# A change to a kernel

A Trainium2 kernel in raw Bass. Each change is traced through the code before it is run; then its result is given, and at the end why.

## The inputs

The reference program's inputs, by name, type and shape:

~~~text
r_user_features: int32 [512, 1]
r_candidate_features: int32 [512, 1]
r_recent_features: int32 [512, 50]
L0_rec_user_emb: float32 [12500, 128]
L0_rec_cand_emb: float32 [2500, 128]
L0_rec_recent_emb: float32 [50, 2500, 128]
L0_rec_gru_W_ih: float32 [384, 128]
L0_rec_gru_W_hh: float32 [384, 128]
L0_rec_gru_b_ih: float32 [384]
L0_rec_gru_b_hh: float32 [384]
L0_rec_att_W1: float32 [512, 32]
L0_rec_att_b1: float32 [32]
L0_rec_att_a1: float32 []
L0_rec_att_W2: float32 [32, 32]
L0_rec_att_b2: float32 [32]
L0_rec_att_a2: float32 []
L0_rec_att_W3: float32 [32, 1]
L0_rec_att_b3: float32 [1]
L0_rec_aug_Wr: float32 [256, 128]
L0_rec_aug_br: float32 [128]
L0_rec_aug_Wu: float32 [256, 128]
L0_rec_aug_bu: float32 [128]
L0_rec_aug_Wh: float32 [256, 128]
L0_rec_aug_bh: float32 [128]
L0_rec_dnn_W1: float32 [384, 128]
L0_rec_dnn_b1: float32 [128]
L0_rec_bn1_g: float32 [128]
L0_rec_bn1_b: float32 [128]
L0_rec_dnn_a1: float32 []
L0_rec_dnn_W2: float32 [128, 64]
L0_rec_dnn_b2: float32 [64]
L0_rec_bn2_g: float32 [64]
L0_rec_bn2_b: float32 [64]
L0_rec_dnn_a2: float32 []
L0_rec_dnn_W3: float32 [64, 1]
L0_rec_dnn_b3: float32 [1]
~~~

## The kernel

This version passes the check below. Lines that stand in the diff are not repeated here, as marked.

~~~python
import concourse.bass as bass
from concourse import mybir
from contextlib import ExitStack
B = 512
P = 128
NC = B // P
T = 50
CANDS = 2500
USERS = 12500
H2 = 64
A = 32
G = P // A
LAG = 5
FIRST = LAG + 1
RING = 8
AHEAD = 4
LOOPS = (T - FIRST - AHEAD) // RING
EPS = 1e-5
(IH_R, IH_Z, IH_N, HH_R, HH_Z, HH_N, AUG_R, AUG_U, AUG_H, DNN_B1, BN1_G, BN1_B, ATT_B1, ATT_B2,
# ... lines 20 to 26 stand in the diff
    fp32r = mybir.dt.float32r
    i32 = mybir.dt.int32
    ALU = mybir.AluOpType
    ACT = mybir.ActivationFunctionType
    with ExitStack() as ctx:
        def sb(name, shape, dt=fp32):
            return ctx.enter_context(nc.sbuf_tensor(name, shape, dt))
        def sem(name):
            return ctx.enter_context(nc.semaphore(name))
        w = sb("w", [P, WEIGHTS, P])
        w_hi = sb("w_hi", [P, SPLIT, P], fp32r)
        w_lo = sb("w_lo", [P, SPLIT, P], fp32r)
        sm = sb("sm", [P, SMALL])
        bias_r = sb("bias_r", [P, 1])
        bias_z = sb("bias_z", [P, 1])
        w1 = sb("w1", [P, 4, A])
        w1_hs = sb("w1_hs", [P, A])
        w1_c = sb("w1_c", [P, G, A])
        w2_diag = sb("w2_diag", [P, P])
        w3_diag = sb("w3_diag", [P, G])
        d2 = sb("d2", [P, H2])
        d3 = sb("d3", [H2, 1])
        identity = sb("identity", [P, P])
        idx_raw = sb("idx_raw", [P, T + 2, NC], i32)
        idx_off = sb("idx_off", [P, T + 2, NC], i32)
        idx_neg = sb("idx_neg", [P, T + 2, NC])
        idx_flt = sb("idx_flt", [P, T + 2, NC])
        idx_all = sb("idx_all", [P, T + 2, NC], i32)
        idx_now = sb("idx_now", [P, AHEAD, NC], i32)
        fix_raw = sb("fix_raw", [P, 2, NC], i32)
        fix_neg = sb("fix_neg", [P, 2, NC])
        fix_flt = sb("fix_flt", [P, 2, NC])
        fix_idx = sb("fix_idx", [P, 2, NC], i32)
        rows = sb("rows", [P, RING, NC, P])
        fix_rows = sb("fix_rows", [P, 2, NC, P])
        x_hi = sb("x_hi", [P, 2, B], fp32r)
        x_lo = sb("x_lo", [P, 2, B], fp32r)
        user_t = sb("user_t", [P, B])
        cand_t = sb("cand_t", [P, B])
        h = sb("h", [P, RING, B])
        h_hi = sb("h_hi", [P, RING, B], fp32r)
        h_lo = sb("h_lo", [P, RING, B], fp32r)
        r = sb("r", [P, B])
        z = sb("z", [P, B])
        rhn = sb("rhn", [P, B])
        n_pre = sb("n_pre", [P, B])
        n = sb("n", [P, B])
        zh = sb("zh", [P, B])
        zn = sb("zn", [P, B])
        hc = sb("hc", [P, G, B])
        att_c = sb("att_c", [P, B])
        att_v1 = sb("att_v1", [P, B])
        att_n1 = sb("att_n1", [P, B])
        att_o1 = sb("att_o1", [P, B])
        att_v2 = sb("att_v2", [P, B])
        att_n2 = sb("att_n2", [P, B])
        att_o2 = sb("att_o2", [P, B])
        score = sb("score", [G, B])
# ... lines 85 to 90 stand in the diff
        rh = sb("rh", [P, B])
        hhat = sb("hhat", [P, B])
        keep = sb("keep", [P, B])
        take = sb("take", [P, B])
        dx = sb("dx", [P, B])
        dy = sb("dy", [P, B])
        dn = sb("dn", [P, B])
        dz1 = sb("dz1", [P, B])
        dz2 = sb("dz2", [H2, B])
        stats = sb("stats", [P, 6])
        aggr = sb("aggr", [P, 2])
        var_eps = sb("var_eps", [P, 1])
        std = sb("std", [P, 1])
        rstd = sb("rstd", [P, 1])
        gain = sb("gain", [P, 1])
        mgain = sb("mgain", [P, 1])
        shift = sb("shift", [P, 1])
        y = sb("y", [1, B])
# ... lines 109 to 115 stand in the diff
        idx_step, idx_ready, idx_copied = map(sem, ("idx_step", "idx_ready", "idx_copied"))
        gathered = [sem(f"gathered{s}") for s in range(RING)]
        fix_gathered = sem("fix_gathered")
        setup_step, w_ready, states_zeroed = map(sem, ("setup_step", "w_ready", "states_zeroed"))
        fix_turned, fix_copied, cand_done, att_c_ready = map(
            sem, ("fix_turned", "fix_copied", "cand_done", "att_c_ready"))
        x_turned, x_hi_ready, x_lo_ready = map(sem, ("x_turned", "x_hi_ready", "x_lo_ready"))
        nx_done, r_done, nh_done, z_done = map(sem, ("nx_done", "r_done", "nh_done", "z_done"))
        r_ready, z_ready, n_ready = map(sem, ("r_ready", "z_ready", "n_ready"))
        rhn_ready, n_pre_ready, zh_ready, zn_ready = map(sem, ("rhn_ready", "n_pre_ready", "zh_ready", "zn_ready"))
        h_ready, h_hi_ready, h_lo_ready, hc_ready = map(sem, ("h_ready", "h_hi_ready", "h_lo_ready", "hc_ready"))
# ... lines 127 to 137 stand in the diff
            return sm[0:parts, c:c + 1]
        def exists(i, k):
            return 0 <= RING * i + k < T if isinstance(i, int) else True
        def count(eng, semaphore, value):
            if not isinstance(value, int) or value > 0:
                eng.wait_ge(semaphore, value)
        def ends_group(i, k):
            return exists(i, k) and (k % G == G - 1 or (isinstance(i, int) and RING * i + k == T - 1))
        def group(i, k):
            return (RING // G) * i + k // G
        def run(eng, step):
            for k in range(FIRST):
                step(0, k)
            with eng.Fori(0, LOOPS) as i:
                for k in range(FIRST, FIRST + RING):
                    step(i, k)
            for k in range(FIRST, T + LAG - RING * LOOPS):
                step(LOOPS, k)
        block = ctx.enter_context(nc.Block())
        @block.sync
        def _(sp):
            sp.dma_start(idx_raw[:, 0:T, :], recent_idx).then_inc(idx_loaded, 16)
            sp.dma_start(fix_raw[:, 0, :], user_idx).then_inc(idx_loaded, 16)
            sp.dma_start(fix_raw[:, 1, :], cand_idx).then_inc(idx_loaded, 16)
            sp.dma_start(w[:, 0:SPLIT, :], weights[:, 0:SPLIT, :]).then_inc(w_loaded, 16)
            sp.dma_start(sm[:], small).then_inc(small_loaded, 16)
            sp.dma_start(w[:, SPLIT:WEIGHTS, :], weights[:, SPLIT:WEIGHTS, :]).then_inc(w_loaded, 16)
            sp.dma_start(w1[:], att_w1).then_inc(att_loaded, 16)
            sp.dma_start(d2[:], dnn_w2).then_inc(dnn_loaded, 16)
            sp.dma_start(d3[:], dnn_w3).then_inc(dnn_loaded, 16)
            sp.wait_ge(diag_cleared, 2)
            for j in range(G):
                block_j = slice(A * j, A * (j + 1))
                sp.dma_start(w2_diag[block_j, block_j], att_w2).then_inc(att_loaded, 16)
# ... lines 172 to 183 stand in the diff
        @block.gpsimd
        def _(pool):
            nc.gpsimd.iota(idx_off[:], pattern=[[CANDS, T + 2], [0, NC]], base=0,
                           channel_multiplier=0).then_inc(offsets_made, 1)
            nc.gpsimd.memset(identity[:], 0.0).then_inc(identity_step, 1)
            pool.wait_ge(identity_step, 1)
            nc.gpsimd.affine_select(out=identity[:], in_=identity[:], compare_op=ALU.not_equal, fill=1.0,
                                    base=0, pattern=[[-1, P]], channel_multiplier=1).then_inc(identity_step, 1)
            def place_indices(i, k):
                if not (isinstance(i, int) and RING * i + k == 0):
                    pool.wait_ge(gathered[(k - 1) % RING], 16 * NC * (i + (k - 1) // RING + 1))
# ... lines 195 to 202 stand in the diff
                        .then_inc(gathered[k % RING], 16)
            pool.wait_ge(idx_ready, 1)
            place_indices(0, 0)
            gather(0, 0)
            for f, table in enumerate((user_emb, cand_emb)):
                for c in range(NC):
                    nc.gpsimd.indirect_dma_start(
                        fix_rows[:, f, c, :], None, table,
                        bass.IndirectOffsetOnAxis(ap=fix_idx[:, f, c:c + 1], axis=0)).then_inc(fix_gathered, 16)
            for k in range(1, AHEAD):
                gather(0, k)
            place_indices(0, AHEAD)
# ... lines 215 to 231 stand in the diff
                    pool.wait_ge(h_ready, t + 1)
# ... lines 233 to 282 stand in the diff
                nc.scalar.activation(std[0:parts], var_eps[0:parts], ACT.Sqrt).then_inc(std_ready, 1)
        @block.vector
        def _(dve):
            nc.vector.memset(w2_diag[:], 0.0).then_inc(diag_cleared, 1)
            nc.vector.memset(w3_diag[:], 0.0).then_inc(diag_cleared, 1)
            for state in (h, h_hi, h_lo):
# ... lines 289 to 294 stand in the diff
            def idx_op(ins):
                nonlocal steps
                steps += 1
                ins.then_inc(idx_step, 1)
                dve.wait_ge(idx_step, steps)
            idx_op(nc.vector.tensor_scalar(idx_neg[:, 0:T, :], idx_raw[:, 0:T, :], 0.0, float(CANDS), ALU.is_lt, ALU.mult))
            idx_op(nc.vector.tensor_tensor(idx_flt[:, 0:T, :], idx_raw[:, 0:T, :], idx_neg[:, 0:T, :], ALU.add))
            idx_op(nc.vector.tensor_scalar(idx_flt[:, 0:T, :], idx_flt[:, 0:T, :], 0.0, float(CANDS - 1), ALU.max, ALU.min))
            for f, size in enumerate((USERS, CANDS)):
                idx_op(nc.vector.tensor_scalar(fix_neg[:, f, :], fix_raw[:, f, :], 0.0, float(size), ALU.is_lt, ALU.mult))
                idx_op(nc.vector.tensor_tensor(fix_flt[:, f, :], fix_raw[:, f, :], fix_neg[:, f, :], ALU.add))
                idx_op(nc.vector.tensor_scalar(fix_idx[:, f, :], fix_flt[:, f, :], 0.0, float(size - 1), ALU.max, ALU.min))
            dve.wait_ge(offsets_made, 1)
            nc.vector.tensor_tensor(idx_all[:, 0:T, :], idx_flt[:, 0:T, :], idx_off[:, 0:T, :], ALU.add)\
                .then_inc(idx_ready, 1)
            dve.wait_ge(w_loaded, 32)
            nc.vector.tensor_copy(w_hi[:], w[:, 0:SPLIT, :]).then_inc(setup_step, 1)
            dve.wait_ge(setup_step, 1)
            nc.vector.tensor_tensor(w_lo[:], w[:, 0:SPLIT, :], w_hi[:].bitcast(fp32), ALU.subtract).then_inc(w_ready, 1)
            dve.wait_ge(small_loaded, 16)
            nc.vector.tensor_tensor(bias_r[:], col(IH_R), col(HH_R), ALU.add).then_inc(w_ready, 1)
            nc.vector.tensor_tensor(bias_z[:], col(IH_Z), col(HH_Z), ALU.add).then_inc(w_ready, 1)
            dve.wait_ge(att_loaded, 16 * (1 + 2 * G))
            nc.vector.tensor_tensor(w1_hs[:], w1[:, 0, :], w1[:, 2, :], ALU.add).then_inc(w_ready, 1)
# ... lines 319 to 328 stand in the diff
            def step(i, k):
                t = RING * i + k
                gru, aug = exists(i, k), exists(i, k - LAG)
                slot = k % RING
# ... lines 333 to 339 stand in the diff
                    nc.vector.scalar_tensor_tensor(out=att_o1[:], in0=att_v1[:], scalar=0.0, in1=att_n1[:],
                                                   op0=ALU.max, op1=ALU.add).then_inc(o1_ready, 1)
                if gru:
                    dve.wait_ge(nh_done, t + 1)
                    dve.wait_ge(r_ready, t + 1)
                    nc.vector.scalar_tensor_tensor(out=rhn[:], in0=ps_nh[:], scalar=col(HH_N), in1=r[:],
                                                   op0=ALU.add, op1=ALU.mult).then_inc(rhn_ready, 1)
                    dve.wait_ge(nx_done, t + 1)
                    dve.wait_ge(rhn_ready, t + 1)
                    nc.vector.tensor_tensor(n_pre[:], ps_nx[:], rhn[:], ALU.add).then_inc(n_pre_ready, 1)
                if aug:
                    s = t - LAG
                    old = ah[:, (k - LAG - 1) % 2, :]
                    dve.wait_ge(ar_ready, s + 1)
                    count(dve, ah_ready, s)
                    nc.vector.tensor_tensor(rh[:], ar[:], old, ALU.mult).then_inc(rh_ready, 1)
                if gru:
                    dve.wait_ge(n_ready, t + 1)
                    nc.vector.scalar_tensor_tensor(out=zn[:], in0=z[:], scalar=1.0, in1=n[:],
                                                   op0=ALU.subtract, op1=ALU.mult).then_inc(zn_ready, 1)
# ... lines 360 to 367 stand in the diff
                if ends_group(i, k - 1):
                    dve.wait_ge(v2_ready, g + 1)
                    nc.vector.tensor_scalar(att_n2[:], att_v2[:], 0.0, col(ATT_A2), ALU.min, ALU.mult).then_inc(n2_ready, 1)
# ... lines 371 to 378 stand in the diff
                                                   op0=ALU.subtract, op1=ALU.mult).then_inc(keep_ready, 1)
                    dve.wait_ge(hhat_ready, s + 1)
                    nc.vector.tensor_tensor(take[:], su[:], hhat[:], ALU.mult).then_inc(take_ready, 1)
# ... lines 382 to 387 stand in the diff
                nonlocal done
                done += 1
                ins.then_inc(dnn_step, 1)
                dve.wait_ge(dnn_step, done)
            for layer, (parts, ps, made, b, g_, b_, a, dst) in enumerate((
                    (P, ps_r, dnn1_done, DNN_B1, BN1_G, BN1_B, DNN_A1, dz1),
                    (H2, ps_z, dnn2_done, DNN_B2, BN2_G, BN2_B, DNN_A2, dz2))):
                on = slice(0, parts)
                dve.wait_ge(made, 1)
                link(nc.vector.tensor_scalar(dx[on], ps[on], col(b, parts), None, ALU.add))
                link(nc.vector.bn_stats(stats[on], dx[on]))
                link(nc.vector.bn_aggr(aggr[on], stats[on]))
                nc.vector.tensor_scalar(var_eps[on], aggr[on, 1:2], EPS, None, ALU.add).then_inc(var_ready, 1)
                dve.wait_ge(std_ready, layer + 1)
                link(nc.vector.reciprocal(rstd[on], std[on]))
                link(nc.vector.tensor_tensor(gain[on], rstd[on], col(g_, parts), ALU.mult))
                link(nc.vector.tensor_tensor(mgain[on], aggr[on, 0:1], gain[on], ALU.mult))
                link(nc.vector.tensor_tensor(shift[on], col(b_, parts), mgain[on], ALU.subtract))
                link(nc.vector.tensor_scalar(dy[on], dx[on], gain[on], shift[on], ALU.mult, ALU.add))
                link(nc.vector.tensor_scalar(dn[on], dy[on], 0.0, col(a, parts), ALU.min, ALU.mult))
                link(nc.vector.scalar_tensor_tensor(out=dst[on], in0=dy[on], scalar=0.0, in1=dn[on],
                                                    op0=ALU.max, op1=ALU.add))
            dve.wait_ge(dnn3_done, 1)
            nc.vector.tensor_scalar(y[:], ps_nx[0:1, :], col(DNN_B3, 1), None, ALU.add).then_inc(y_ready, 1)
        @block.tensor
        def _(pe):
# ... lines 414 to 420 stand in the diff
                turn(rows[:, k % RING], x_turned)
            def exact(ps, block_, hi, lo, start, stop):
# ... lines 423 to 435 stand in the diff
                exact(ps_z, W_IZ, hi, lo, True, False)
            pe.wait_ge(identity_step, 2)
            pe.wait_ge(fix_gathered, 16 * 2 * NC)
            turn(fix_rows[:, 0], fix_turned)
# ... lines 440 to 455 stand in the diff
                    hi, lo = h_hi[:, prev, :], h_lo[:, prev, :]
                    count(pe, h_hi_ready, t)
                    mm(ps_r[:], w_hi[:, W_HR, :], hi, start=False, stop=False)
                    mm(ps_r[:], w_lo[:, W_HR, :], hi, start=False, stop=False)
                    count(pe, rhn_ready, t)
                    mm(ps_nh[:], w_hi[:, W_HN, :], hi, start=True, stop=False)
                    mm(ps_nh[:], w_lo[:, W_HN, :], hi, start=False, stop=False)
                    count(pe, h_lo_ready, t)
                    mm(ps_r[:], w_hi[:, W_HR, :], lo, start=False, stop=True).then_inc(r_done, 1)
# ... lines 465 to 516 stand in the diff
            mm(ps_r[:], w[:, W_DU, :], user_t[:], start=True, stop=False)
            mm(ps_r[:], w[:, W_DC, :], cand_t[:], start=False, stop=False)
            pe.wait_ge(ah_ready, T)
            mm(ps_r[:], w[:, W_DH, :], ah[:, (T - 1) % 2, :], start=False, stop=True).then_inc(dnn1_done, 1)
            pe.wait_ge(dnn_loaded, 32)
            pe.wait_ge(dnn_step, 10)
            mm(ps_z[0:H2, :], d2[:], dz1[:], start=True, stop=True).then_inc(dnn2_done, 1)
            pe.wait_ge(dnn_step, 20)
            mm(ps_nx[0:1, :], d3[:], dz2[:], start=True, stop=True).then_inc(dnn3_done, 1)
def kernel(**inputs):
    import numpy as np
    import concourse.bacc as bacc
    from concourse.bass_utils import run_bass_kernel_spmd
    x = {name.replace("L0_rec_", ""): np.asarray(a) for name, a in inputs.items()}
    def rows_of(a, n):
        return a.reshape(n, P, a.shape[1]).transpose(1, 0, 2)
    def chunks(idx):
        return np.ascontiguousarray(idx.reshape(NC, P, -1).transpose(1, 2, 0))
    ih, hh = rows_of(x["gru_W_ih"], 3), rows_of(x["gru_W_hh"], 3)
    wr, wu, wh = (rows_of(x[k], 2) for k in ("aug_Wr", "aug_Wu", "aug_Wh"))
    dnn = rows_of(x["dnn_W1"], 3)
    weights = np.empty((P, WEIGHTS, P), np.float32)
    for block, a in ((W_IR, ih[:, 0].T), (W_IZ, ih[:, 1].T), (W_IN, ih[:, 2].T),
                     (W_HR, hh[:, 0].T), (W_HZ, hh[:, 1].T), (W_HN, hh[:, 2].T),
                     (W_ARX, wr[:, 0]), (W_ARH, wr[:, 1]), (W_AUX, wu[:, 0]), (W_AUH, wu[:, 1]),
                     (W_AHH, wh[:, 0]), (W_AHX, wh[:, 1]), (W_DU, dnn[:, 0]), (W_DC, dnn[:, 1]), (W_DH, dnn[:, 2])):
        weights[:, block] = a
    small = np.zeros((P, SMALL), np.float32)
    for c, a in ((IH_R, x["gru_b_ih"][0:P]), (IH_Z, x["gru_b_ih"][P:2 * P]), (IH_N, x["gru_b_ih"][2 * P:]),
                 (HH_R, x["gru_b_hh"][0:P]), (HH_Z, x["gru_b_hh"][P:2 * P]), (HH_N, x["gru_b_hh"][2 * P:]),
                 (AUG_R, x["aug_br"]), (AUG_U, x["aug_bu"]), (AUG_H, x["aug_bh"]),
                 (DNN_B1, x["dnn_b1"]), (BN1_G, x["bn1_g"]), (BN1_B, x["bn1_b"]),
                 (ATT_B1, np.tile(x["att_b1"], G)), (ATT_B2, np.tile(x["att_b2"], G)),
                 (DNN_B2, x["dnn_b2"]), (BN2_G, x["bn2_g"]), (BN2_B, x["bn2_b"])):
        small[0:a.shape[0], c] = a
    for c, name in ((ATT_A1, "att_a1"), (ATT_A2, "att_a2"), (DNN_A1, "dnn_a1"), (DNN_A2, "dnn_a2"),
                    (ATT_B3, "att_b3"), (DNN_B3, "dnn_b3")):
        small[:, c] = x[name].reshape(())
    arrays = {
        "recent_idx": chunks(x["r_recent_features"]),
        "user_idx": chunks(x["r_user_features"])[:, 0],
        "cand_idx": chunks(x["r_candidate_features"])[:, 0],
        "user_emb": x["user_emb"],
        "cand_emb": x["cand_emb"],
        "recent_emb": x["recent_emb"].reshape(T * CANDS, P),
        "weights": weights,
        "small": small,
        "att_w1": rows_of(x["att_W1"], 4),
        "att_w2": x["att_W2"],
        "att_w3": x["att_W3"],
        "dnn_w2": x["dnn_W2"],
        "dnn_w3": x["dnn_W3"],
    }
    arrays = {name: np.ascontiguousarray(a) for name, a in arrays.items()}
    nc = bacc.Bacc("TRN2", target_bir_lowering=False, num_devices=1)
    aps = {name: nc.dram_tensor(name, a.shape, mybir.dt.from_np(a.dtype), kind="ExternalInput").ap()
           for name, a in arrays.items()}
    out = nc.dram_tensor("out", (1, B), mybir.dt.float32, kind="ExternalOutput").ap()
    recommender(nc, **aps, out=out)
    result = run_bass_kernel_spmd(nc, [arrays], core_ids=[0])
    return result.results[0]["out"].reshape(B, 1)
~~~

## The check

Each version is built for the chip and then run in the instruction-level simulator with its race detector on. The run must end, and the outputs must be finite and agree with the reference within bounds. A version can fail by a data race, a semaphore race, a deadlock, NaN or inf, wrong values, a read of memory that it has not written, or a refusal by the build. The simulator fills memory that was never written with NaN and refuses most reads of bytes that still belong to an earlier tile.

## Change 1, to the kernel above

~~~diff
--- before.py
+++ after.py
@@ -20,7 +20,7 @@
  DNN_B2, BN2_G, BN2_B, ATT_A1, ATT_A2, DNN_A1, DNN_A2, ATT_B3, DNN_B3, SMALL) = range(24)
 (W_IR, W_IZ, W_IN, W_HR, W_HZ, W_HN, W_ARX, W_AUX, W_AHX, W_ARH, W_AUH, W_AHH,
  W_DU, W_DC, W_DH, WEIGHTS) = range(16)
-SPLIT = W_AHX + 1
+SPLIT = W_AUH + 1
 def recommender(nc, recent_idx, user_idx, cand_idx, user_emb, cand_emb, recent_emb,
                 weights, small, att_w1, att_w2, att_w3, dnn_w2, dnn_w3, out):
     fp32 = mybir.dt.float32
@@ -85,6 +85,8 @@
         score_all = sb("score_all", [P, 2, G, B])
         score_dram = nc.dram_tensor("score_dram", [G, B], fp32, kind="Internal").ap()
         ah = sb("ah", [P, 2, B])
+        ah_hi = sb("ah_hi", [P, B], fp32r)
+        ah_lo = sb("ah_lo", [P, B], fp32r)
         ar = sb("ar", [P, B])
         au = sb("au", [P, B])
         su = sb("su", [P, B])
@@ -109,7 +111,8 @@
         def bank(name):
             return ctx.enter_context(nc.psum_tensor(name, [P, B], fp32))
         ps_r, ps_z, ps_nx, ps_nh = bank("ps_r"), bank("ps_z"), bank("ps_nx"), bank("ps_nh")
-        ps_ar, ps_au, ps_ah, ps_misc = bank("ps_ar"), bank("ps_au"), bank("ps_ah"), bank("ps_misc")
+        ps_x, ps_att, ps_au = bank("ps_x"), bank("ps_att"), bank("ps_au")
+        ps_a = bank("ps_a")
         idx_loaded, small_loaded, w_loaded, att_loaded, dnn_loaded = map(
             sem, ("idx_loaded", "small_loaded", "w_loaded", "att_loaded", "dnn_loaded"))
         diag_cleared, identity_step, offsets_made = map(sem, ("diag_cleared", "identity_step", "offsets_made"))
@@ -127,11 +130,12 @@
         att1_done, att2_done, att3_done = map(sem, ("att1_done", "att2_done", "att3_done"))
         v1_ready, n1_ready, o1_ready, v2_ready, n2_ready, o2_ready = map(
             sem, ("v1_ready", "n1_ready", "o1_ready", "v2_ready", "n2_ready", "o2_ready"))
-        score_ready, score_stored, score_spread = map(sem, ("score_ready", "score_stored", "score_spread"))
+        score_ready, score_stored = map(sem, ("score_ready", "score_stored"))
+        spread = [sem(f"spread{j}") for j in range(G)]
         ar_done, au_done, ah_done = map(sem, ("ar_done", "au_done", "ah_done"))
         ar_ready, au_ready, hhat_ready = map(sem, ("ar_ready", "au_ready", "hhat_ready"))
-        rh_ready, su_ready, keep_ready, take_ready, ah_ready = map(
-            sem, ("rh_ready", "su_ready", "keep_ready", "take_ready", "ah_ready"))
+        rh_ready, su_ready, keep_ready, take_ready, ah_ready, ah_hi_ready, ah_lo_ready = map(
+            sem, ("rh_ready", "su_ready", "keep_ready", "take_ready", "ah_ready", "ah_hi_ready", "ah_lo_ready"))
         dnn1_done, dnn2_done, dnn3_done, dnn_step, var_ready, std_ready, y_ready, stored = map(
             sem, ("dnn1_done", "dnn2_done", "dnn3_done", "dnn_step", "var_ready", "std_ready", "y_ready", "stored"))
         def col(c, parts=P):
@@ -172,12 +176,14 @@
                 sp.dma_start(w3_diag[block_j, j:j + 1], att_w3).then_inc(att_loaded, 16)
             for g in range(-(-T // G)):
                 sp.wait_ge(score_ready, g + 1)
-                count(sp, score_spread, 16 * g)
+                for j in range(G):
+                    count(sp, spread[j], 16 * g)
                 sp.dma_start(score_dram, score[:]).then_inc(score_stored, 16)
                 sp.wait_ge(score_stored, 16 * g + 16)
                 count(sp, su_ready, G * g - G)
-                sp.dma_start(score_all[:, g % 2, :, :],
-                             score_dram.unsqueeze(0).broadcast_to([P, G, B])).then_inc(score_spread, 16)
+                for j in range(G):
+                    sp.dma_start(score_all[:, g % 2, j, :], score_dram[j:j + 1, :].broadcast_to([P, B]))\
+                        .then_inc(spread[j], 16)
             sp.wait_ge(y_ready, 1)
             sp.dma_start(out, y[:]).then_inc(stored, 16)
             sp.wait_ge(stored, 16)
@@ -195,8 +201,8 @@
                 nc.gpsimd.tensor_copy(idx_now[:], idx_all[:, bass.ds(RING * i + k, AHEAD), :])\
                     .then_inc(idx_copied, 1)
                 pool.wait_ge(idx_copied, (RING // AHEAD) * i + k // AHEAD + 1)
-            def gather(i, k):
-                for c in range(NC):
+            def gather(i, k, chunks=range(NC)):
+                for c in chunks:
                     nc.gpsimd.indirect_dma_start(
                         rows[:, k % RING, c, :], None, recent_emb,
                         bass.IndirectOffsetOnAxis(ap=idx_now[:, k % AHEAD, c:c + 1], axis=0))\
@@ -215,17 +221,21 @@
             def step(i, k):
                 t = RING * i + k
                 if exists(i, k + AHEAD):
-                    gather(i, k + AHEAD)
+                    gather(i, k + AHEAD, (0, 1))
                 if exists(i, k):
                     pool.wait_ge(z_ready, t + 1)
                     count(pool, h_ready, t)
                     nc.gpsimd.tensor_tensor(zh[:], z[:], h[:, (k - 1) % RING, :], ALU.mult).then_inc(zh_ready, 1)
+                if exists(i, k + AHEAD):
+                    gather(i, k + AHEAD, (2,))
                 if exists(i, k - LAG):
                     s = t - LAG
-                    pool.wait_ge(score_spread, 16 * group(i, k - LAG) + 16)
+                    pool.wait_ge(spread[(k - LAG) % G], 16 * group(i, k - LAG) + 16)
                     pool.wait_ge(au_ready, s + 1)
                     nc.gpsimd.tensor_tensor(su[:], au[:], score_all[:, ((k - LAG) // G) % 2, (k - LAG) % G, :],
                                             ALU.mult).then_inc(su_ready, 1)
+                if exists(i, k + AHEAD):
+                    gather(i, k + AHEAD, (3,))
                 if (k + 1) % AHEAD == 0 and exists(i, k + 1 + AHEAD):
                     place_indices(i, k + 1 + AHEAD)
                 if exists(i, k):
@@ -233,50 +243,55 @@
                     nc.gpsimd.tensor_tensor(hc[:, k % G, :], h[:, k % RING, :], cand_t[:], ALU.mult)\
                         .then_inc(hc_ready, 1)
             pool.wait_ge(fix_copied, 2)
-            pool.wait_ge(states_zeroed, 4)
+            pool.wait_ge(states_zeroed, 6)
             run(pool, step)
         @block.scalar
         def _(act):
             def split_x(i, k):
                 act.wait_ge(x_turned, RING * i + k + 1)
-                nc.scalar.activation(x_hi[:, k % 2, :], ps_misc[:], ACT.Copy).then_inc(x_hi_ready, 1)
+                nc.scalar.activation(x_hi[:, k % 2, :], ps_x[:], ACT.Copy).then_inc(x_hi_ready, 1)
             for f, dst in enumerate((user_t, cand_t)):
                 act.wait_ge(fix_turned, f + 1)
-                nc.scalar.activation(dst[:], ps_misc[:], ACT.Copy).then_inc(fix_copied, 1)
+                nc.scalar.activation(dst[:], ps_x[:], ACT.Copy).then_inc(fix_copied, 1)
             split_x(0, 0)
             split_x(0, 1)
             def step(i, k):
                 t = RING * i + k
+                s = t - LAG
                 gru, aug = exists(i, k), exists(i, k - LAG)
+                if ends_group(i, k - 2):
+                    g = group(i, k - 2)
+                    act.wait_ge(att3_done, g + 1)
+                    count(act, score_stored, 16 * g)
+                    nc.scalar.activation(score[:], ps_att[0:G, :], ACT.Sigmoid, bias=col(ATT_B3, G))\
+                        .then_inc(score_ready, 1)
                 if gru:
                     act.wait_ge(r_done, t + 1)
                     nc.scalar.activation(r[:], ps_r[:], ACT.Sigmoid, bias=bias_r[:]).then_inc(r_ready, 1)
                     act.wait_ge(z_done, t + 1)
                     nc.scalar.activation(z[:], ps_z[:], ACT.Sigmoid, bias=bias_z[:]).then_inc(z_ready, 1)
                 if aug:
-                    s = t - LAG
                     act.wait_ge(ar_done, s + 1)
-                    nc.scalar.activation(ar[:], ps_ar[:], ACT.Sigmoid, bias=col(AUG_R)).then_inc(ar_ready, 1)
+                    nc.scalar.activation(ar[:], ps_a[:], ACT.Sigmoid, bias=col(AUG_R)).then_inc(ar_ready, 1)
                 if gru:
                     act.wait_ge(n_pre_ready, t + 1)
                     nc.scalar.activation(n[:], n_pre[:], ACT.Tanh, bias=col(IH_N)).then_inc(n_ready, 1)
-                if ends_group(i, k - 1):
-                    g = group(i, k - 1)
-                    act.wait_ge(att2_done, g + 1)
-                    nc.scalar.activation(att_v2[:], ps_misc[:], ACT.Identity, bias=col(ATT_B2)).then_inc(v2_ready, 1)
                 if aug:
                     act.wait_ge(au_done, s + 1)
                     nc.scalar.activation(au[:], ps_au[:], ACT.Sigmoid, bias=col(AUG_U)).then_inc(au_ready, 1)
+                if ends_group(i, k - 1):
+                    act.wait_ge(att2_done, group(i, k - 1) + 1)
+                    nc.scalar.activation(att_v2[:], ps_att[:], ACT.Identity, bias=col(ATT_B2)).then_inc(v2_ready, 1)
                 if exists(i, k + 2):
                     split_x(i, k + 2)
+                if gru:
+                    act.wait_ge(h_ready, t + 1)
+                    nc.scalar.activation(h_hi[:, k % RING, :], h[:, k % RING, :], ACT.Copy).then_inc(h_hi_ready, 1)
                 if aug:
                     act.wait_ge(ah_done, s + 1)
-                    nc.scalar.activation(hhat[:], ps_ah[:], ACT.Tanh, bias=col(AUG_H)).then_inc(hhat_ready, 1)
-                if ends_group(i, k - 1):
-                    act.wait_ge(att3_done, g + 1)
-                    count(act, score_stored, 16 * g)
-                    nc.scalar.activation(score[:], ps_misc[0:G, :], ACT.Sigmoid, bias=col(ATT_B3, G))\
-                        .then_inc(score_ready, 1)
+                    nc.scalar.activation(hhat[:], ps_a[:], ACT.Tanh, bias=col(AUG_H)).then_inc(hhat_ready, 1)
+                    act.wait_ge(ah_ready, s + 1)
+                    nc.scalar.activation(ah_hi[:], ah[:, (k - LAG) % 2, :], ACT.Copy).then_inc(ah_hi_ready, 1)
             run(act, step)
             for layer, parts in ((0, P), (1, H2)):
                 act.wait_ge(var_ready, layer + 1)
@@ -289,6 +304,8 @@
                 last = state[:, RING - 1, :]
                 nc.vector.memset(last.bitcast(fp32) if state is not h else last, 0.0).then_inc(states_zeroed, 1)
             nc.vector.memset(ah[:, 1, :], 0.0).then_inc(states_zeroed, 1)
+            for state in (ah_hi, ah_lo):
+                nc.vector.memset(state[:].bitcast(fp32), 0.0).then_inc(states_zeroed, 1)
             nc.vector.memset(idx_all[:], 0).then_inc(idx_step, 1)
             dve.wait_ge(idx_loaded, 48)
             steps = 1
@@ -319,10 +336,10 @@
             for j in range(G):
                 nc.vector.tensor_tensor(w1_c[:, j, :], w1[:, 1, :], w1[:, 2, :], ALU.subtract).then_inc(w_ready, 1)
             dve.wait_ge(cand_done, 1)
-            nc.vector.tensor_scalar(att_c[:], ps_misc[:], col(ATT_B1), None, ALU.add).then_inc(att_c_ready, 1)
+            nc.vector.tensor_scalar(att_c[:], ps_att[:], col(ATT_B1), None, ALU.add).then_inc(att_c_ready, 1)
             def split_x(i, k):
                 dve.wait_ge(x_hi_ready, RING * i + k + 1)
-                nc.vector.tensor_tensor(x_lo[:, k % 2, :], ps_misc[:], x_hi[:, k % 2, :].bitcast(fp32),
+                nc.vector.tensor_tensor(x_lo[:, k % 2, :], ps_x[:], x_hi[:, k % 2, :].bitcast(fp32),
                                         ALU.subtract).then_inc(x_lo_ready, 1)
             split_x(0, 0)
             split_x(0, 1)
@@ -333,7 +350,7 @@
                 if ends_group(i, k - 1):
                     g = group(i, k - 1)
                     dve.wait_ge(att1_done, g + 1)
-                    nc.vector.tensor_tensor(att_v1[:], ps_misc[:], att_c[:], ALU.add).then_inc(v1_ready, 1)
+                    nc.vector.tensor_tensor(att_v1[:], ps_att[:], att_c[:], ALU.add).then_inc(v1_ready, 1)
                     dve.wait_ge(v1_ready, g + 1)
                     nc.vector.tensor_scalar(att_n1[:], att_v1[:], 0.0, col(ATT_A1), ALU.min, ALU.mult).then_inc(n1_ready, 1)
                     dve.wait_ge(n1_ready, g + 1)
@@ -360,8 +377,10 @@
                     dve.wait_ge(zh_ready, t + 1)
                     dve.wait_ge(zn_ready, t + 1)
                     nc.vector.tensor_tensor(h[:, slot, :], zh[:], zn[:], ALU.subtract).then_inc(h_ready, 1)
+                if exists(i, k + 2):
+                    split_x(i, k + 2)
+                if gru:
                     dve.wait_ge(h_ready, t + 1)
-                    nc.vector.tensor_copy(h_hi[:, slot, :], h[:, slot, :]).then_inc(h_hi_ready, 1)
                     dve.wait_ge(h_hi_ready, t + 1)
                     nc.vector.tensor_tensor(h_lo[:, slot, :], h[:, slot, :], h_hi[:, slot, :].bitcast(fp32),
                                             ALU.subtract).then_inc(h_lo_ready, 1)
@@ -371,8 +390,6 @@
                     dve.wait_ge(n2_ready, g + 1)
                     nc.vector.scalar_tensor_tensor(out=att_o2[:], in0=att_v2[:], scalar=0.0, in1=att_n2[:],
                                                    op0=ALU.max, op1=ALU.add).then_inc(o2_ready, 1)
-                if exists(i, k + 2):
-                    split_x(i, k + 2)
                 if aug:
                     dve.wait_ge(su_ready, s + 1)
                     nc.vector.scalar_tensor_tensor(out=keep[:], in0=su[:], scalar=1.0, in1=old,
@@ -382,6 +399,10 @@
                     dve.wait_ge(keep_ready, s + 1)
                     dve.wait_ge(take_ready, s + 1)
                     nc.vector.tensor_tensor(ah[:, (k - LAG) % 2, :], take[:], keep[:], ALU.subtract).then_inc(ah_ready, 1)
+                    dve.wait_ge(ah_ready, s + 1)
+                    dve.wait_ge(ah_hi_ready, s + 1)
+                    nc.vector.tensor_tensor(ah_lo[:], ah[:, (k - LAG) % 2, :], ah_hi[:].bitcast(fp32),
+                                            ALU.subtract).then_inc(ah_lo_ready, 1)
             run(dve, step)
             done = 0
             def link(ins):
@@ -414,7 +435,7 @@
             mm = nc.tensor.matmul
             def turn(src, semaphore):
                 for c in range(NC):
-                    last = nc.tensor.transpose(ps_misc[:, c * P:(c + 1) * P], src[:, c, :], identity[:])
+                    last = nc.tensor.transpose(ps_x[:, c * P:(c + 1) * P], src[:, c, :], identity[:])
                 last.then_inc(semaphore, 1)
             def turn_x(i, k):
                 pe.wait_ge(gathered[k % RING], 16 * NC * (i + k // RING + 1))
@@ -423,13 +444,15 @@
                 mm(ps[:], w_hi[:, block_, :], hi, start=start, stop=False)
                 mm(ps[:], w_lo[:, block_, :], hi, start=False, stop=False)
                 return mm(ps[:], w_hi[:, block_, :], lo, start=False, stop=stop)
-            def input_gates(i, k):
+            def input_gate_r(i, k):
                 t = RING * i + k
                 pe.wait_ge(x_hi_ready, t + 1)
                 pe.wait_ge(x_lo_ready, t + 1)
+                count(pe, r_ready, t)
+                exact(ps_r, W_IR, x_hi[:, k % 2, :], x_lo[:, k % 2, :], True, False)
+            def input_gates_nz(i, k):
+                t = RING * i + k
                 hi, lo = x_hi[:, k % 2, :], x_lo[:, k % 2, :]
-                count(pe, r_ready, t)
-                exact(ps_r, W_IR, hi, lo, True, False)
                 count(pe, n_pre_ready, t)
                 exact(ps_nx, W_IN, hi, lo, True, True).then_inc(nx_done, 1)
                 count(pe, z_ready, t)
@@ -440,16 +463,17 @@
             pe.wait_ge(fix_copied, 1)
             turn(fix_rows[:, 1], fix_turned)
             pe.wait_ge(fix_copied, 2)
+            turn_x(0, 0)
             pe.wait_ge(w_ready, 4 + G)
-            mm(ps_misc[:], w1_c[:].rearrange("p g a -> p (g a)"), cand_t[:], start=True, stop=True).then_inc(cand_done, 1)
-            pe.wait_ge(att_c_ready, 1)
-            turn_x(0, 0)
+            mm(ps_att[:], w1_c[:].rearrange("p g a -> p (g a)"), cand_t[:], start=True, stop=True).then_inc(cand_done, 1)
             pe.wait_ge(x_lo_ready, 1)
             turn_x(0, 1)
-            input_gates(0, 0)
-            pe.wait_ge(states_zeroed, 4)
+            input_gate_r(0, 0)
+            input_gates_nz(0, 0)
+            pe.wait_ge(states_zeroed, 6)
             def step(i, k):
                 t = RING * i + k
+                s = t - LAG
                 gru, aug = exists(i, k), exists(i, k - LAG)
                 prev = (k - 1) % RING
                 if gru:
@@ -465,52 +489,48 @@
                     mm(ps_nh[:], w_hi[:, W_HN, :], lo, start=False, stop=True).then_inc(nh_done, 1)
                     exact(ps_z, W_HZ, hi, lo, False, True).then_inc(z_done, 1)
                 if aug:
-                    s = t - LAG
-                    old = ah[:, (k - LAG - 1) % 2, :]
-                    count(pe, ah_ready, s)
-                    mm(ps_ar[:], w[:, W_ARH, :], old, start=False, stop=True).then_inc(ar_done, 1)
+                    count(pe, ah_hi_ready, s)
+                    mm(ps_a[:], w_hi[:, W_ARH, :], ah_hi[:], start=False, stop=False)
+                    mm(ps_a[:], w_lo[:, W_ARH, :], ah_hi[:], start=False, stop=False)
+                    count(pe, ah_lo_ready, s)
+                    mm(ps_a[:], w_hi[:, W_ARH, :], ah_lo[:], start=False, stop=True).then_inc(ar_done, 1)
                 if ends_group(i, k - 1):
                     g = group(i, k - 1)
                     pe.wait_ge(o1_ready, g + 1)
-                    mm(ps_misc[:], w2_diag[:], att_o1[:], start=True, stop=True).then_inc(att2_done, 1)
-                if aug:
-                    mm(ps_au[:], w[:, W_AUH, :], old, start=False, stop=True).then_inc(au_done, 1)
+                    mm(ps_att[:], w2_diag[:], att_o1[:], start=True, stop=True).then_inc(att2_done, 1)
+                if aug:
+                    exact(ps_au, W_AUH, ah_hi[:], ah_lo[:], False, True).then_inc(au_done, 1)
                 if exists(i, k + 2):
-                    if ends_group(i, k - 1):
-                        pe.wait_ge(v2_ready, g + 1)
-                    elif ends_group(i, k - 2):
-                        pe.wait_ge(score_ready, group(i, k - 2) + 1)
-                    else:
-                        pe.wait_ge(x_lo_ready, t + 2)
+                    count(pe, x_lo_ready, t + 2)
                     turn_x(i, k + 2)
+                if aug:
+                    slot = (k - LAG) % RING
+                    pe.wait_ge(ar_ready, s + 1)
+                    exact(ps_a, W_AHX, h_hi[:, slot, :], h_lo[:, slot, :], True, False)
                 if exists(i, k + 1):
-                    input_gates(i, k + 1)
-                if aug:
-                    slot = (k - LAG) % RING
-                    count(pe, hhat_ready, s)
-                    exact(ps_ah, W_AHX, h_hi[:, slot, :], h_lo[:, slot, :], True, False)
+                    input_gate_r(i, k + 1)
+                if aug:
                     pe.wait_ge(rh_ready, s + 1)
-                    mm(ps_ah[:], w[:, W_AHH, :], rh[:], start=False, stop=True).then_inc(ah_done, 1)
+                    mm(ps_a[:], w[:, W_AHH, :], rh[:], start=False, stop=True).then_inc(ah_done, 1)
+                if exists(i, k + 1):
+                    input_gates_nz(i, k + 1)
                 if exists(i, k - LAG + 1):
                     slot = (k - LAG + 1) % RING
-                    count(pe, ar_ready, t - LAG + 1)
-                    exact(ps_ar, W_ARX, h_hi[:, slot, :], h_lo[:, slot, :], True, False)
-                    count(pe, au_ready, t - LAG + 1)
+                    count(pe, au_ready, s + 1)
                     exact(ps_au, W_AUX, h_hi[:, slot, :], h_lo[:, slot, :], True, False)
+                    count(pe, hhat_ready, s + 1)
+                    exact(ps_a, W_ARX, h_hi[:, slot, :], h_lo[:, slot, :], True, False)
                 if ends_group(i, k - 1):
-                    if exists(i, k + 2):
-                        pe.wait_ge(x_lo_ready, t + 3)
                     pe.wait_ge(o2_ready, g + 1)
-                    mm(ps_misc[0:G, :], w3_diag[:], att_o2[:], start=True, stop=True).then_inc(att3_done, 1)
+                    mm(ps_att[0:G, :], w3_diag[:], att_o2[:], start=True, stop=True).then_inc(att3_done, 1)
                 if ends_group(i, k):
-                    if exists(i, k + 2):
-                        pe.wait_ge(x_lo_ready, t + 3)
                     first = k - k % G
+                    count(pe, score_ready, group(i, k))
                     pe.wait_ge(hc_ready, t + 1)
                     for j in range(G):
-                        mm(ps_misc[A * j:A * (j + 1), :], w1_hs[:], h[:, (first + j) % RING, :], start=True, stop=False)
+                        mm(ps_att[A * j:A * (j + 1), :], w1_hs[:], h[:, (first + j) % RING, :], start=True, stop=False)
                     for j in range(G):
-                        last = mm(ps_misc[A * j:A * (j + 1), :], w1[:, 3, :], hc[:, j, :], start=False, stop=True)
+                        last = mm(ps_att[A * j:A * (j + 1), :], w1[:, 3, :], hc[:, j, :], start=False, stop=True)
                     last.then_inc(att1_done, 1)
             run(pe, step)
             pe.wait_ge(w_loaded, 32)
~~~

### Trace

1. Hunks in order.
 - `SPLIT = W_AUH + 1` goes from 9 to 11, which lengthens `w_hi`/`w_lo`.
 - New buffers `ah_hi` and `ah_lo`, [128,512] fp32r.
 - `ps_ar, ps_ah, ps_misc` become `ps_x, ps_att, ps_a`; `ps_au` stays.
 - `score_spread` becomes `spread[0..3]`; `ah_hi_ready`, `ah_lo_ready` are new.
 - SP sends four row broadcasts per group.
 - Pool issues each gather as chunks (0,1), (2), (3).
 - Scalar moves the score to step k-2, takes over the `h_hi` copy and adds `ah_hi`.
 - Vector zeroes two more states, moves `split_x`, drops its `h_hi` copy and adds `ah_lo`.
 - Tensor splits `input_gates`, shares `ps_a` between two gates, uses `exact` for W_AUH and drops the wait on `att_c_ready`.

2. Space and operands. There are eight banks: r, z, nx, nh, x, att, au, a. At 2 KiB each that is 16 KiB, exactly full. SBUF growth is 4096 B for `ah_hi`/`ah_lo` and 2048 B for the weights. Large items in bytes: w and its splits 18944, rows 16384, fix_rows 4096, x splits 8192, user/cand 4096, h splits 49152, seven gate tiles 14336, hc 8192, att 14336, score 2048, score_all 16384, ah and its splits 8192, twelve tiles 24576, y 2048. With about 7000 B of small ones the total is near 198000, against about 212990 usable. It fits with some 15 KB spare. W_ARH=9 and W_AUH=10 lie inside SPLIT=11, and W_AHH=11 is still read from `w`, which both loads fill before `dve.wait_ge(w_loaded, 32)`.

3. Zeroed states. Vector increments `states_zeroed` for h, h_hi, h_lo, ah, ah_hi, ah_lo, which makes 6. Both waits now say 6. At s=0 `count(pe, ah_hi_ready, 0)` waits for nothing, so W_ARH reads the zeroed `ah_hi`, covered by the 6.

4. Scores. For g=0, score_ready 1, store, then four broadcasts each add 16 to their own `spread[j]`. Pool at s=0 waits `spread[0]` >= 16, at s=3 `spread[3]` >= 16. In the loop at i=2, k=9, s=20, group = 4+1 = 5 and the wait is 96 on `spread[0]`. That is six broadcasts, g=0..5, as required. Could a broadcast of g+1 fill the count early? `count(sp, spread[j], 16 * g)` for every j stops the next one until all are complete. Overwriting half g%2 waits `su_ready` 4g-4, past the last read of group g-2. The final group is 12: SP waits su_ready 44, and s=48,49 read rows 0 and 1. Each source is `score_dram[j:j+1, :]`, a repeated source row, and the destination has 128 partitions.

5. Score at k-2. With T=50 the groups end at t=3,7,...,47,49. In the prologue k=5 gives k-2=3; loop k=9 and 13 give 7 and 11; the tail has k=9 (t=47) and k=11 (t=49). k=13 names t=51 and `exists` is false. That makes 13 scores in all. The score of group g is made at the start of Scalar step 4g+5, the step in which `su` for s=4g needs it. Its `att3_done` comes from Tensor step 4g+4, so this does not close a cycle. For the last group the score appears at step 51, ahead of s=48 at step 53.

6. `ps_att` reuse. att1 writes it, v1 reads it, att2 waits `o1_ready` (after v1), Scalar reads v2, att3 waits `o2_ready` (after n2 and v2), score reads it, and the next att1 has `count(pe, score_ready, group(i, k))`. For g=1 that is score_ready 1, made in step 5, while att1 runs in step 7. The chain is closed within the steps.

7. `ps_a` reuse. In step 4, ARX for s=0 starts the bank with `count(..., s + 1)` = 0. In step 5, ARH finishes and `ar_done` rises; AHX with start=True waits `ar_ready` 1; AHH waits `rh_ready`; ARX for s=1 waits `hhat_ready` 1. Only one group is open at a time, so the Trainium skill's PSUM warning about two `first_mm` groups in a bank does not bite. At t=54, s+1=50 does not exist and the last ARX was at t=53.

8. `ah_hi`, `ah_lo`. Scalar writes `ah_hi` after `ah_ready` s+1. Could the Tensor engine still read the old value? `ah` needs `take`, hence `su`, hence `au_ready` s+1, hence `au_done`, which is on the last matmul reading `ah_hi`/`ah_lo`. Matmuls complete in program order by the TensorE page of the Trainium skill. Vector then writes `ah_lo` after `ah_hi_ready` s+1, and Tensor waits `ah_lo_ready` s before the lo product. W_AUH comes after both waits. The `ar` and `au` overwrites are covered by the same chain.

9. `h_hi` on Scalar. It waits `h_ready` t+1; Vector's `h_lo` waits `h_hi_ready` t+1; Tensor at t+1 counts both. Slot reuse: W_AHX at t reads slot t-5, rewritten at t+3 after `h_ready` t+4, which needs later matmuls. Scalar's Copy into fp32r is the form already used for `x_hi`.

10. `ps_x` and cycles. `count(pe, x_lo_ready, t + 2)` before turning t+2 means x of t+1 has been read; Vector did that in step t-1, or in setup for t=0. Within a step: Vector does h, then split_x(t+2), then h_lo; Scalar does n, au, v2, split_x, then h_hi; Tensor turns t+2 after AUH. Does any wait point back? AUH needs `ah_lo` of s-1 and att2 needs o1, both earlier. AHH needs `rh`, before Vector's split_x. hhat follows `h_hi`, which needs only `h`. `h` needs `zh`, which Pool issues before its wait for `au`. No loop closes. In the tail at t=48, k+2 does not exist and both split_x calls and the turn are skipped together.

11. Pool chunks. All four chunks of t+4 are issued by the end of step t, before `place_indices` waits for the full 64 per trip. Each `turn_x` waits the same full multiple, so partial counts meet no wait. Chunk (3) of t+4 follows `su` of step t, while the row is wanted in Tensor step t+2, so nothing waits in a ring.

12. The removed `pe.wait_ge(att_c_ready, 1)`. Who now orders att_c's write before v1, and its read of `ps_att` before att1 at step 3? No printed line waits on `att_c_ready`. Vector issues att_c, then split_x(0,0) with `x_lo_ready`, on which Tensor waits before input_gate_r and all later work; v1 waits `att1_done`. The Trainium skill calls the VectorE queue strict FIFO, and has a held-back next op start only once the pipe is empty; a later increment after a PSUM read by the same engine therefore stands behind att_c. Its warning concerns consecutive ops with no wait at all; here dozens of ops and waits intervene. On hardware the bytes are safe. Whether the detector credits a later increment of the same engine is not settled by a stated rule, though Tensor's many matmuls without increments depend on such credit.

13. Weighing. Bank sharing, counts, loop ends and step order all close. The riskiest access is the first att1 write to `ps_att` after att_c's read, closed through `pe.wait_ge(x_lo_ready, 1)` behind the in-order Vector queue. If that credit is refused, a data race is met first. The forecast is that the version passes.

Verdict before the run: it passes the check (chance of passing: 77 in 100).

### Result

The version failed with a semaphore race.

~~~text
SemaphoreRace: The program ends on core 0 but no engine of the core is ordered after these semaphore increments. Wait for each on core 0 before the program ends (a plain Pool drain also waits for Pool's own DMAs):
  semaphore $158 spread2: SP (I-218) (incremented it to 208)
  semaphore $159 spread3: SP (I-219) (incremented it to 208)
~~~

## Trying a fix

The message says that the last increments of `spread2` and `spread3`, both to 208, are ordered before nothing on the core. SP's loop runs `-(-T // G)` = 13 groups and adds 16 to every `spread[j]` per group, which gives 208. Inside the loop `count(sp, spread[j], 16 * g)` asks for at most 192, at g=12. Pool waits only for the row that it reads: group 12 holds s=48 and s=49, so it asks 208 of `spread[0]` and `spread[1]` alone. Splitting `score_spread` into four set this off, since one count had covered all rows. A repair can supply a wait for 208 on rows 2 and 3. SP's tail, before `sp.wait_ge(y_ready, 1)`, serves all four rows, keeps the split and holds back no compute engine. No other printed semaphore of the change is named.

~~~diff
--- before.py
+++ after.py
@@ -185,4 +185,6 @@
                     sp.dma_start(score_all[:, g % 2, j, :], score_dram[j:j + 1, :].broadcast_to([P, B]))\
                         .then_inc(spread[j], 16)
+            for j in range(G):
+                sp.wait_ge(spread[j], 16 * (-(-T // G)))
             sp.wait_ge(y_ready, 1)
             sp.dma_start(out, y[:]).then_inc(stored, 16)
~~~

SP issues all 13 broadcasts per row before the new waits, so each count reaches exactly 208 and the waits end without help from another engine; no cycle can form. Nothing is allocated and no data order changes. The failing run reached its end and named only two semaphores, so `att_c_ready` and the gathers appear to be covered. What remains is a fault in the values or a race that this message hid, which is unlikely. Chance of passing: 93 in 100.

The patched version passed the check.

The pass confirms that waits for 208 on all four rows remove the fault, which is a cure; the patched version was not run on a chip. The waits on `spread[0]` and `spread[1]` repeat what Pool already asks. The forecast's "no data order changes" is not exact: the store of `y` is now also ordered after the last broadcasts of rows 2 and 3, with which it shares no bytes. The other place to mend is `for j in range(G):`, which still copies two unread rows at g=12.

## Why change 1 failed

The rule comes from the message: before the program ends, some engine must be ordered after each DMA increment. Before the change, one `score_spread` counted the broadcast of all four rows, and Pool's wait for 208 at s=48 covered the last one. Rows 2 and 3 of that group are never read, so no value depends on them; what a DMA or increment still outstanding at program end does on a chip was not run.

The trace in hindsight. Step 4 stopped short. It wrote "The final group is 12: SP waits su_ready 44, and s=48,49 read rows 0 and 1", and so held the deciding fact. It asked only whether counts could be met early or bytes overwritten, not whether a broadcast that nobody reads still needs a wait. Listing each semaphore's final value (208) beside its highest printed wait (208, 208, 192, 192) would have shown the two open ends before the run. Knowing that the checker objects to them needed its end-of-program rule.

Step 13's "counts, loop ends" that "all close" repeats the omission. It also ranked the wrong place as riskiest: the dropped `att_c_ready` wait of step 12 is not named in the message, and the patched version passes with it still dropped. Step 12's "On hardware the bytes are safe" goes further than that pass or the queue order it cites can show.

To carry over. When one DMA semaphore is split into one per row, compare each new semaphore's final value with the highest wait on it, especially where the last group is partial (50 is not a multiple of 4); a DMA increment that no engine is ordered after fails this check even if its data is never read.
